# First version of a hand-synchronised DLRM tower: embedding gathers, pairwise dot products and a three-layer MLP on five engines

A Trainium2 kernel in raw Bass, reviewed for correctness before it was run.

## The reference

~~~python
import numpy as np
import jax
import jax.numpy as jnp
def _softmax(x, axis=-1):
    return jax.nn.softmax(x, axis=axis)
def _gelu(x):
    return jax.nn.gelu(x, approximate=True)
def _silu(x):
    return jax.nn.silu(x)
def _sigmoid(x):
    return jax.nn.sigmoid(x)
def _layernorm(x, axis=-1, eps=1e-05):
    m = jnp.mean(x, axis=axis, keepdims=True)
    v = jnp.var(x, axis=axis, keepdims=True)
    return (x - m) / jnp.sqrt(v + eps)
def _scatter_add(tgt, idx, src, axis=0):
    return tgt.at[idx].add(src)
def _segment_sum(src, seg, n):
    return jax.ops.segment_sum(src, seg, n)
kernel_name = 'mk_dlrm_tower_d1_rec_r8_e0dba3'
def setup_inputs(seed: int=0):
    np.random.seed(seed)
    _w = jnp.asarray
    def _rec_inputs():
        import jax
        import jax.numpy as jnp
        _tk = jax.random.key(seed)
        ids = jnp.stack([jax.random.randint(jax.random.fold_in(_tk, 200 + f), (512,), 0, v, jnp.int32) for f, v in enumerate([125000, 1000, 1250, 1250, 12500, 1000, 1250, 12500, 1000, 12500, 1250, 12500, 12500, 12500, 12500, 12500, 12500, 1000, 1000, 1000, 1000, 1000, 1000, 1000, 1000, 1000])], axis=1)
        tbl_0 = 0.05 * jax.random.normal(jax.random.fold_in(_tk, 500 + 0), (125000, 128), jnp.float32)
        tbl_1 = 0.05 * jax.random.normal(jax.random.fold_in(_tk, 500 + 1), (1000, 128), jnp.float32)
        tbl_2 = 0.05 * jax.random.normal(jax.random.fold_in(_tk, 500 + 2), (1250, 128), jnp.float32)
        tbl_3 = 0.05 * jax.random.normal(jax.random.fold_in(_tk, 500 + 3), (1250, 128), jnp.float32)
        tbl_4 = 0.05 * jax.random.normal(jax.random.fold_in(_tk, 500 + 4), (12500, 128), jnp.float32)
        tbl_5 = 0.05 * jax.random.normal(jax.random.fold_in(_tk, 500 + 5), (1000, 128), jnp.float32)
        tbl_6 = 0.05 * jax.random.normal(jax.random.fold_in(_tk, 500 + 6), (1250, 128), jnp.float32)
        tbl_7 = 0.05 * jax.random.normal(jax.random.fold_in(_tk, 500 + 7), (12500, 128), jnp.float32)
        tbl_8 = 0.05 * jax.random.normal(jax.random.fold_in(_tk, 500 + 8), (1000, 128), jnp.float32)
        tbl_9 = 0.05 * jax.random.normal(jax.random.fold_in(_tk, 500 + 9), (12500, 128), jnp.float32)
        tbl_10 = 0.05 * jax.random.normal(jax.random.fold_in(_tk, 500 + 10), (1250, 128), jnp.float32)
        tbl_11 = 0.05 * jax.random.normal(jax.random.fold_in(_tk, 500 + 11), (12500, 128), jnp.float32)
        tbl_12 = 0.05 * jax.random.normal(jax.random.fold_in(_tk, 500 + 12), (12500, 128), jnp.float32)
        tbl_13 = 0.05 * jax.random.normal(jax.random.fold_in(_tk, 500 + 13), (12500, 128), jnp.float32)
        tbl_14 = 0.05 * jax.random.normal(jax.random.fold_in(_tk, 500 + 14), (12500, 128), jnp.float32)
        tbl_15 = 0.05 * jax.random.normal(jax.random.fold_in(_tk, 500 + 15), (12500, 128), jnp.float32)
        tbl_16 = 0.05 * jax.random.normal(jax.random.fold_in(_tk, 500 + 16), (12500, 128), jnp.float32)
        tbl_17 = 0.05 * jax.random.normal(jax.random.fold_in(_tk, 500 + 17), (1000, 128), jnp.float32)
        tbl_18 = 0.05 * jax.random.normal(jax.random.fold_in(_tk, 500 + 18), (1000, 128), jnp.float32)
        tbl_19 = 0.05 * jax.random.normal(jax.random.fold_in(_tk, 500 + 19), (1000, 128), jnp.float32)
        tbl_20 = 0.05 * jax.random.normal(jax.random.fold_in(_tk, 500 + 20), (1000, 128), jnp.float32)
        tbl_21 = 0.05 * jax.random.normal(jax.random.fold_in(_tk, 500 + 21), (1000, 128), jnp.float32)
        tbl_22 = 0.05 * jax.random.normal(jax.random.fold_in(_tk, 500 + 22), (1000, 128), jnp.float32)
        tbl_23 = 0.05 * jax.random.normal(jax.random.fold_in(_tk, 500 + 23), (1000, 128), jnp.float32)
        tbl_24 = 0.05 * jax.random.normal(jax.random.fold_in(_tk, 500 + 24), (1000, 128), jnp.float32)
        tbl_25 = 0.05 * jax.random.normal(jax.random.fold_in(_tk, 500 + 25), (1000, 128), jnp.float32)
        _rk = jax.random.fold_in(_tk, 7)
        r_dense_features = -0.000520686 + 1.00062 * jax.random.normal(jax.random.fold_in(_rk, 101), (512, 128), jnp.float32)
        W_top1 = 0.0405887 * jax.random.normal(jax.random.fold_in(_tk, 801), (607, 512), jnp.float32)
        W_top2 = 0.0441942 * jax.random.normal(jax.random.fold_in(_tk, 802), (512, 256), jnp.float32)
        W_top3 = 0.0625 * jax.random.normal(jax.random.fold_in(_tk, 803), (256, 1), jnp.float32)
        b_top1 = jnp.zeros((512,), jnp.float32)
        b_top2 = jnp.zeros((256,), jnp.float32)
        return (r_dense_features, ids, tbl_0, tbl_1, tbl_2, tbl_3, tbl_4, tbl_5, tbl_6, tbl_7, tbl_8, tbl_9, tbl_10, tbl_11, tbl_12, tbl_13, tbl_14, tbl_15, tbl_16, tbl_17, tbl_18, tbl_19, tbl_20, tbl_21, tbl_22, tbl_23, tbl_24, tbl_25, W_top1, b_top1, W_top2, b_top2, W_top3)
    r_dense_features, ids, tbl_0, tbl_1, tbl_2, tbl_3, tbl_4, tbl_5, tbl_6, tbl_7, tbl_8, tbl_9, tbl_10, tbl_11, tbl_12, tbl_13, tbl_14, tbl_15, tbl_16, tbl_17, tbl_18, tbl_19, tbl_20, tbl_21, tbl_22, tbl_23, tbl_24, tbl_25, W_top1, b_top1, W_top2, b_top2, W_top3 = _rec_inputs()
    def _L0_rec_setup():
        import jax, jax.numpy as jnp
        import numpy as np
        B, F, D = (2048, 26, 128)
        key = jax.random.key(seed)
        k1, k2 = jax.random.split(key)
        dense_features = jax.random.normal(k1, (B, D), dtype=jnp.float32)
        sparse_values = jax.random.normal(k2, (B, F, D), dtype=jnp.float32)
        return {'dense_features': dense_features, 'sparse_values': sparse_values}
    _L0_rec_all = _L0_rec_setup()
    _L0_rec_in = {k: v for k, v in _L0_rec_all.items() if k in ()}
    del _L0_rec_all
    return {'r_dense_features': r_dense_features, 'ids': ids, 'tbl_0': tbl_0, 'tbl_1': tbl_1, 'tbl_2': tbl_2, 'tbl_3': tbl_3, 'tbl_4': tbl_4, 'tbl_5': tbl_5, 'tbl_6': tbl_6, 'tbl_7': tbl_7, 'tbl_8': tbl_8, 'tbl_9': tbl_9, 'tbl_10': tbl_10, 'tbl_11': tbl_11, 'tbl_12': tbl_12, 'tbl_13': tbl_13, 'tbl_14': tbl_14, 'tbl_15': tbl_15, 'tbl_16': tbl_16, 'tbl_17': tbl_17, 'tbl_18': tbl_18, 'tbl_19': tbl_19, 'tbl_20': tbl_20, 'tbl_21': tbl_21, 'tbl_22': tbl_22, 'tbl_23': tbl_23, 'tbl_24': tbl_24, 'tbl_25': tbl_25, 'W_top1': W_top1, 'b_top1': b_top1, 'W_top2': W_top2, 'b_top2': b_top2, 'W_top3': W_top3}
def reference(r_dense_features, ids, tbl_0, tbl_1, tbl_2, tbl_3, tbl_4, tbl_5, tbl_6, tbl_7, tbl_8, tbl_9, tbl_10, tbl_11, tbl_12, tbl_13, tbl_14, tbl_15, tbl_16, tbl_17, tbl_18, tbl_19, tbl_20, tbl_21, tbl_22, tbl_23, tbl_24, tbl_25, W_top1, b_top1, W_top2, b_top2, W_top3):
    import jax
    import jax.numpy as jnp
    def _L0_rec_ref(dense_features, sparse_values):
        import jax, jax.numpy as jnp
        import numpy as np
        B, F, D = (2048, 26, 128)
        sd = jnp.einsum('bfd,bd->bf', sparse_values, dense_features)
        ss = jnp.einsum('bfd,bgd->bfg', sparse_values, sparse_values)
        iu, ju = jnp.triu_indices(F, k=1)
        pairs = ss[:, iu, ju]
        return jnp.concatenate([dense_features, sd, pairs], axis=1)
    e = jnp.stack([tbl_0[ids[:, 0]], tbl_1[ids[:, 1]], tbl_2[ids[:, 2]], tbl_3[ids[:, 3]], tbl_4[ids[:, 4]], tbl_5[ids[:, 5]], tbl_6[ids[:, 6]], tbl_7[ids[:, 7]], tbl_8[ids[:, 8]], tbl_9[ids[:, 9]], tbl_10[ids[:, 10]], tbl_11[ids[:, 11]], tbl_12[ids[:, 12]], tbl_13[ids[:, 13]], tbl_14[ids[:, 14]], tbl_15[ids[:, 15]], tbl_16[ids[:, 16]], tbl_17[ids[:, 17]], tbl_18[ids[:, 18]], tbl_19[ids[:, 19]], tbl_20[ids[:, 20]], tbl_21[ids[:, 21]], tbl_22[ids[:, 22]], tbl_23[ids[:, 23]], tbl_24[ids[:, 24]], tbl_25[ids[:, 25]]], axis=1)
    z = _L0_rec_ref(r_dense_features, e)
    z = z.reshape(z.shape[0], -1)
    h = jnp.concatenate([z, r_dense_features], axis=1)
    h = jnp.maximum(h @ W_top1 + b_top1, 0.0)
    h = jnp.maximum(h @ W_top2 + b_top2, 0.0)
    y = h @ W_top3
    return y
_drawn_inputs = setup_inputs
def setup_inputs(seed=0):
    import zlib
    import numpy as np
    out = dict(_drawn_inputs(seed))
    spreads = {'b_top1': (0.0, 0.1), 'b_top2': (0.0, 0.1)}
    factors = {}
    for name, (base, spread) in spreads.items():
        noise = np.random.default_rng([zlib.crc32(name.encode()), seed]).standard_normal(out[name].shape)
        drawn = base * np.exp(spread * noise) if base else spread * noise
        out[name] = jnp.asarray(drawn.astype(out[name].dtype))
    for name, factor in factors.items():
        out[name] = (out[name] * factor).astype(out[name].dtype)
    return out
~~~

## The kernel

A first version; none has passed the check yet.

The kernel processes the batch of 512 in four tiles of 128. It gathers 26 embedding rows per sample, transposes them, and forms each sample's Gram matrix with small matmuls that write the four 32-partition quadrants of PSUM. Two rounds of transposes turn the Gram entries into columns over the batch, in a padded order of 384 rows; `W_top1` is loaded in the same order, with zeros under the padding. The MLP then runs with features on partitions, and VectorE and ScalarE share the PSUM evacuation by bank parity under explicit semaphores.

~~~python
from contextlib import ExitStack
import numpy as np
import concourse.bass as bass
from concourse import mybir
F32 = mybir.dt.float32
I32 = mybir.dt.int32
U32 = mybir.dt.uint32
ALU = mybir.AluOpType
ACT = mybir.ActivationFunctionType
P = 128
PER_BANK = 4
QUADRANT = 32
GROUPS = P // QUADRANT
def column_groups(slots):
    out, place = [], 0
    for first, count in [(0, 2), (2, 2)] + [(c, 4) for c in range(4, slots - 3, 4)] + [(slots - 3, 2)]:
        rows = slots - 1 - first
        out.append((first, count, first + 1, rows, place))
        place += count * rows
    return out, place
def build_dlrm_tower(nc, dense, ids, tables, w_top1, b_top1, w_top2, b_top2, w_top3, out):
    B, D = dense.shape
    F = ids.shape[1]
    H1, H2 = w_top2.shape
    TILES = B // P
    HALVES = 2
    SLOTS = F + 1
    LOTS = -(-SLOTS // PER_BANK)
    QUADS = P // GROUPS
    PER_GRAM_BANK = QUADS // 2
    BLOCKS, PAIR_ROWS = column_groups(SLOTS)
    CHUNKS = PAIR_ROWS // P
    M1, M2 = H1 // P, H2 // P
    assert D == P and B % (P * HALVES) == 0 and PAIR_ROWS % P == 0 and H1 % P == 0 and H2 % P == 0
    assert PER_GRAM_BANK * QUADRANT == 512 and M1 * P == 512
    PAIRS0 = D
    DENSE1 = PAIRS0 + SLOTS * (SLOTS - 1) // 2
    assert w_top1.shape[0] == DENSE1 + D
    def lot(k):
        return range(PER_BANK * k, min(PER_BANK * (k + 1), SLOTS))
    weight_runs = []
    for first, count, _, rows, place in BLOCKS:
        for i in range(count):
            c = first + i
            src = PAIRS0 + sum(SLOTS - 1 - k for k in range(c))
            dst, n = place + i * rows + i, rows - i
            while n:
                m = min(n, P - dst % P)
                weight_runs.append((src, dst, m))
                src, dst, n = src + m, dst + m, n - m
    dense_v = dense.rearrange("(p t) d -> p t d", t=TILES)
    ids_v = ids.rearrange("(p t) f -> p t f", t=TILES)
    out_v = out.rearrange("(p t) o -> p (t o)", t=TILES)
    with ExitStack() as ctx:
        def sb(name, shape, dt=F32):
            return ctx.enter_context(nc.sbuf_tensor(name, shape, dt))
        def ps(name, shape):
            return ctx.enter_context(nc.psum_tensor(name, shape, F32))
        def sem(name):
            return ctx.enter_context(nc.semaphore(name))
        ident = sb("ident", [P, P])
        index = sb("index", [P, TILES, F], I32)
        rows = sb("rows", [P, HALVES, SLOTS, D])
        feat = sb("feat", [P, HALVES, P, QUADRANT])
        dense_t = sb("dense_t", [P, HALVES, P])
        gram = sb("gram", [P, SLOTS - 1, QUADS])
        pairs = sb("pairs", [QUADS, GROUPS, PAIR_ROWS])
        pairs_t = sb("pairs_t", [P, CHUNKS, P])
        h1 = sb("h1", [P, M1, P])
        h2 = sb("h2", [P, M2, P])
        w1_pairs = sb("w1_pairs", [P, CHUNKS, H1])
        w1_dense = sb("w1_dense", [P, 2, H1])
        w2 = sb("w2", [P, M1, H2])
        vectors = sb("vectors", [M1 + 2 * M2, P])
        columns = sb("columns", [P, M1 + 2 * M2])
        scores = sb("scores", [P, TILES])
        turned = ps("turned", [P, 2, PER_BANK, P])
        gram_ps = ps("gram_ps", [P, 2, PER_GRAM_BANK, QUADRANT])
        quads_ps = ps("quads_ps", [P, 2, PER_BANK, P])
        late = ps("late", [P, 512])
        h1_ps = ps("h1_ps", [P, M1, P])
        pairs_ps = late[:, 0:CHUNKS * P].rearrange("p (c b) -> p c b", c=CHUNKS)
        h2_ps = late[:, 0:M2 * P].rearrange("p (m b) -> p m b", m=M2)
        score_ps = late[:, 0:1]
        index_loaded = sem("index_loaded")
        dense_loaded = [sem(f"dense_loaded{h}") for h in range(HALVES)]
        lot_gathered = [[sem(f"lot_gathered{h}_{k}") for k in range(LOTS)] for h in range(HALVES)]
        w1_pairs_loaded = sem("w1_pairs_loaded")
        w1_dense_loaded = sem("w1_dense_loaded")
        w2_loaded = sem("w2_loaded")
        vectors_loaded = sem("vectors_loaded")
        ident_zeroed = sem("ident_zeroed")
        ident_ready = sem("ident_ready")
        w1_zeroed = sem("w1_zeroed")
        gram_zeroed = sem("gram_zeroed")
        columns_turned = sem("columns_turned")
        columns_ready = sem("columns_ready")
        lot_turned = sem("lot_turned")
        lot_even_kept = sem("lot_even_kept")
        lot_odd_kept = sem("lot_odd_kept")
        gram_made = sem("gram_made")
        gram_kept0 = sem("gram_kept0")
        gram_kept1 = sem("gram_kept1")
        quads_turned = sem("quads_turned")
        quads_even_kept = sem("quads_even_kept")
        quads_odd_kept = sem("quads_odd_kept")
        pairs_turned = sem("pairs_turned")
        pairs_kept = sem("pairs_kept")
        h1_made = sem("h1_made")
        h1_kept = sem("h1_kept")
        h2_made = sem("h2_made")
        h2_kept = sem("h2_kept")
        score_made = sem("score_made")
        score_kept = sem("score_kept")
        stored = sem("stored")
        block = ctx.enter_context(nc.Block())
        EVEN, ODD = (LOTS + 1) // 2, LOTS // 2
        bank_blocks = [[b for b in BLOCKS if b[0] // PER_BANK == k] for k in range(-(-(SLOTS - 1) // PER_BANK))]
        BANKS = len(bank_blocks)
        EVEN_B, ODD_B = (BANKS + 1) // 2, BANKS // 2
        def keep_lot(copy, half, k):
            s = lot(k)
            return copy(feat[:, half, :, s[0]:s[-1] + 1].rearrange("d b s -> d s b"),
                        turned[:, k % 2, 0:len(s), :])
        def keep_gram(copy, k):
            q = slice(PER_GRAM_BANK * k, PER_GRAM_BANK * (k + 1))
            return copy(gram[:, :, q].rearrange("p c q -> p q c"), gram_ps[:, k, :, 0:SLOTS - 1])
        def keep_quads(copy, k):
            for first, count, row, n, place in bank_blocks[k]:
                src = quads_ps[0:QUADS, k % 2, first % PER_BANK:first % PER_BANK + count, :]
                src = src.rearrange("q c (j s) -> q c j s", j=GROUPS)[:, :, :, row:row + n]
                dst = pairs[:, :, place:place + count * n].rearrange("q j (c s) -> q c j s", c=count)
                last = copy(dst, src)
            return last
        @block.sync
        def _(sp):
            sp.dma_start(index[:], ids_v).then_inc(index_loaded, 16)
            for half in range(HALVES):
                sp.dma_start(rows[:, half, 0, :], dense_v[:, half, :]).then_inc(dense_loaded[half], 16)
            vec = [(b_top1, M1), (b_top2, M2), (w_top3, M2)]
            at = 0
            for v, m in vec:
                src = v.rearrange("(m p) o -> m (p o)", m=m) if len(v.shape) == 2 else v.rearrange("(m p) -> m p", m=m)
                sp.dma_start(vectors[at:at + m, :], src).then_inc(vectors_loaded, 16)
                at += m
            sp.wait_ge(w1_zeroed, 1)
            for src, dst, n in weight_runs:
                sp.dma_start(w1_pairs[dst % P:dst % P + n, dst // P, :],
                             w_top1[src:src + n, :]).then_inc(w1_pairs_loaded, 16)
            for tile in range(HALVES, TILES):
                sp.wait_ge(lot_turned, LOTS * (tile - HALVES) + 1)
                sp.dma_start(rows[:, tile % HALVES, 0, :],
                             dense_v[:, tile, :]).then_inc(dense_loaded[tile % HALVES], 16)
            sp.wait_ge(score_kept, TILES)
            sp.dma_start(out_v, scores[:]).then_inc(stored, 16)
            sp.wait_ge(stored, 16)
        @block.gpsimd
        def _(pool):
            pool.wait_ge(ident_zeroed, 1)
            nc.gpsimd.affine_select(out=ident[:], in_=ident[:], compare_op=ALU.not_equal, fill=1.0, base=0,
                                    pattern=[[-1, P]], channel_multiplier=1).then_inc(ident_ready, 1)
            pool.wait_ge(index_loaded, 16)
            for tile in range(TILES):
                for f in range(F):
                    k = (f + 1) // PER_BANK
                    if tile >= HALVES and (f == 0 or (f + 1) % PER_BANK == 0):
                        pool.wait_ge(lot_turned, LOTS * (tile - HALVES) + k + 1)
                    nc.gpsimd.indirect_dma_start(
                        out=rows[:, tile % HALVES, f + 1, :], out_offset=None, in_=tables[f],
                        in_offset=bass.IndirectOffsetOnAxis(ap=index[:, tile, f:f + 1].bitcast(U32), axis=0),
                    ).then_inc(lot_gathered[tile % HALVES][k], 16)
        @block.tensor
        def _(pe):
            pe.wait_ge(ident_ready, 1)
            pe.wait_ge(vectors_loaded, 48)
            n = M1 + 2 * M2
            pe.transpose(late[:, 0:n], vectors[:], ident[0:n, 0:n]).then_inc(columns_turned, 1)
            for tile in range(TILES):
                half, turn = tile % HALVES, tile // HALVES
                for k in range(LOTS):
                    if k == 0:
                        pe.wait_ge(dense_loaded[half], 16 * (turn + 1))
                    gathers = len([s for s in lot(k) if s > 0])
                    pe.wait_ge(lot_gathered[half][k], 16 * gathers * (turn + 1))
                    if k >= 2:
                        pe.wait_ge([lot_even_kept, lot_odd_kept][k % 2], [EVEN, ODD][k % 2] * tile + k // 2)
                    else:
                        pe.wait_ge([lot_even_kept, lot_odd_kept][k % 2], [EVEN, ODD][k % 2] * tile)
                    for s in lot(k):
                        mm = pe.transpose(turned[:, k % 2, s % PER_BANK, :], rows[:, half, s, :], ident[:])
                    mm.then_inc(lot_turned, 1)
                pe.wait_ge(lot_even_kept, EVEN * (tile + 1))
                pe.wait_ge(lot_odd_kept, ODD * (tile + 1))
                if tile == 0:
                    pe.wait_ge(gram_zeroed, 1)
                for bank, kept in enumerate([gram_kept0, gram_kept1]):
                    pe.wait_ge(kept, tile)
                    for q in range(PER_GRAM_BANK):
                        for j in range(GROUPS):
                            f = feat[:, half, QUADS * j + PER_GRAM_BANK * bank + q, 0:SLOTS]
                            mm = pe.matmul(gram_ps[QUADRANT * j:QUADRANT * j + SLOTS, bank, q, 0:SLOTS], f, f,
                                           start=True, stop=True)
                    mm.then_inc(gram_made, 1)
                pe.wait_ge(gram_kept0, tile + 1)
                pe.wait_ge(gram_kept1, tile + 1)
                for k in range(BANKS):
                    kept, per = [(quads_even_kept, EVEN_B), (quads_odd_kept, ODD_B)][k % 2]
                    pe.wait_ge(kept, per * tile + k // 2)
                    for c in range(PER_BANK * k, min(PER_BANK * (k + 1), SLOTS - 1)):
                        mm = pe.transpose(quads_ps[0:QUADS, k % 2, c % PER_BANK, :], gram[:, c, :], ident[:])
                    mm.then_inc(quads_turned, 1)
                pe.wait_ge(quads_even_kept, EVEN_B * (tile + 1))
                pe.wait_ge(quads_odd_kept, ODD_B * (tile + 1))
                if tile == 0:
                    pe.wait_ge(columns_ready, 1)
                pe.wait_ge(score_kept, tile)
                for c in range(CHUNKS):
                    for j in range(GROUPS):
                        mm = pe.transpose(pairs_ps[:, c, QUADS * j:QUADS * (j + 1)],
                                          pairs[:, j, P * c:P * (c + 1)], ident[0:QUADS, 0:QUADS])
                mm.then_inc(pairs_turned, 1)
                if tile == 0:
                    pe.wait_ge(w1_dense_loaded, 32)
                    pe.wait_ge(w1_pairs_loaded, 16 * len(weight_runs))
                    pe.wait_ge(w2_loaded, 16)
                pe.wait_ge(pairs_kept, tile + 1)
                for m in range(M1):
                    for c in range(2):
                        pe.matmul(h1_ps[:, m, :], w1_dense[:, c, P * m:P * (m + 1)], dense_t[:, half, :],
                                  start=(c == 0), stop=False)
                    for c in range(CHUNKS):
                        mm = pe.matmul(h1_ps[:, m, :], w1_pairs[:, c, P * m:P * (m + 1)], pairs_t[:, c, :],
                                       start=False, stop=(c == CHUNKS - 1))
                mm.then_inc(h1_made, 1)
                pe.wait_ge(h1_kept, tile + 1)
                for m in range(M2):
                    for c in range(M1):
                        mm = pe.matmul(h2_ps[:, m, :], w2[:, c, P * m:P * (m + 1)], h1[:, c, :],
                                       start=(c == 0), stop=(c == M1 - 1))
                mm.then_inc(h2_made, 1)
                pe.wait_ge(h2_kept, tile + 1)
                for c in range(M2):
                    mm = pe.matmul(score_ps, h2[:, c, :], columns[:, M1 + M2 + c:M1 + M2 + c + 1],
                                   start=(c == 0), stop=(c == M2 - 1))
                mm.then_inc(score_made, 1)
        @block.vector
        def _(dve):
            nc.vector.memset(ident[:], 0.0).then_inc(ident_zeroed, 1)
            nc.vector.memset(w1_pairs[:], 0.0).then_inc(w1_zeroed, 1)
            nc.vector.memset(gram_ps[:], 0.0).then_inc(gram_zeroed, 1)
            dve.wait_ge(columns_turned, 1)
            nc.vector.tensor_copy(columns[:], late[:, 0:M1 + 2 * M2]).then_inc(columns_ready, 1)
            for tile in range(TILES):
                half = tile % HALVES
                for k in range(0, LOTS, 2):
                    dve.wait_ge(lot_turned, LOTS * tile + k + 1)
                    if tile >= HALVES and k == 0:
                        dve.wait_ge(gram_made, 2 * (tile - HALVES + 1))
                        dve.wait_ge(h1_made, tile - HALVES + 1)
                    if k == 0:
                        nc.vector.tensor_copy(dense_t[:, half, :], turned[:, 0, 0, :])
                    keep_lot(nc.vector.tensor_copy, half, k).then_inc(lot_even_kept, 1)
                dve.wait_ge(gram_made, 2 * tile + 1)
                if tile:
                    dve.wait_ge(quads_turned, BANKS * tile)
                keep_gram(nc.vector.tensor_copy, 0).then_inc(gram_kept0, 1)
                for k in range(0, BANKS, 2):
                    dve.wait_ge(quads_turned, BANKS * tile + k + 1)
                    if tile and k == 0:
                        dve.wait_ge(pairs_turned, tile)
                    keep_quads(nc.vector.tensor_copy, k).then_inc(quads_even_kept, 1)
                dve.wait_ge(pairs_turned, tile + 1)
                if tile:
                    dve.wait_ge(h1_made, tile)
                nc.vector.tensor_copy(pairs_t[:], pairs_ps).then_inc(pairs_kept, 1)
                dve.wait_ge(h2_made, tile + 1)
                if tile:
                    dve.wait_ge(score_made, tile)
                for m in range(M2):
                    last = nc.vector.tensor_scalar(h2[:, m, :], h2_ps[:, m, :], columns[:, M1 + m:M1 + m + 1], 0.0,
                                                   ALU.add, ALU.max)
                last.then_inc(h2_kept, 1)
                dve.wait_ge(score_made, tile + 1)
                nc.vector.tensor_copy(scores[:, tile:tile + 1], score_ps).then_inc(score_kept, 1)
        @block.scalar
        def _(act):
            for c, first in enumerate([0, DENSE1]):
                act.dma_start(w1_dense[:, c, :], w_top1[first:first + D, :]).then_inc(w1_dense_loaded, 16)
            act.dma_start(w2[:], w_top2.rearrange("(c p) n -> p c n", p=P)).then_inc(w2_loaded, 16)
            for tile in range(TILES):
                half = tile % HALVES
                for k in range(1, LOTS, 2):
                    act.wait_ge(lot_turned, LOTS * tile + k + 1)
                    if tile >= HALVES and k == 1:
                        act.wait_ge(gram_made, 2 * (tile - HALVES + 1))
                    keep_lot(nc.scalar.copy, half, k).then_inc(lot_odd_kept, 1)
                act.wait_ge(gram_made, 2 * tile + 2)
                if tile:
                    act.wait_ge(quads_turned, BANKS * tile)
                keep_gram(nc.scalar.copy, 1).then_inc(gram_kept1, 1)
                for k in range(1, BANKS, 2):
                    act.wait_ge(quads_turned, BANKS * tile + k + 1)
                    if tile and k == 1:
                        act.wait_ge(pairs_turned, tile)
                    keep_quads(nc.scalar.copy, k).then_inc(quads_odd_kept, 1)
                act.wait_ge(h1_made, tile + 1)
                if tile == 0:
                    act.wait_ge(columns_ready, 1)
                if tile:
                    act.wait_ge(h2_made, tile)
                for m in range(M1):
                    last = nc.scalar.activation(h1[:, m, :], h1_ps[:, m, :], ACT.Relu, bias=columns[:, m:m + 1])
                last.then_inc(h1_kept, 1)
def kernel(**inputs):
    import concourse.bacc as bacc
    from concourse.bass_utils import run_bass_kernel_spmd
    nc = bacc.Bacc("TRN2", target_bir_lowering=False, num_devices=1)
    arrays, aps = {}, {}
    for name, value in inputs.items():
        a = np.ascontiguousarray(value)
        arrays[f"in_{name}"] = a
        aps[name] = nc.dram_tensor(f"in_{name}", a.shape, mybir.dt.from_np(a.dtype), kind="ExternalInput").ap()
    batch, fields = inputs["ids"].shape
    out = nc.dram_tensor("scores_out", (batch, 1), F32, kind="ExternalOutput").ap()
    build_dlrm_tower(nc, aps["r_dense_features"], aps["ids"], [aps[f"tbl_{f}"] for f in range(fields)],
                     aps["W_top1"], aps["b_top1"], aps["W_top2"], aps["b_top2"], aps["W_top3"], out)
    r = run_bass_kernel_spmd(nc, [arrays], core_ids=[0])
    return r.results[0]["scores_out"]
~~~

## The check

The check is the build for the chip, then a run in the instruction-level simulator with its race detector on. The run must end, and the outputs must be finite and agree with the reference within bounds. The ways it can end:

A. it passes
B. a data race: two accesses to the same memory (SBUF, PSUM or DRAM) that nothing orders, a PSUM bank conflict among them
C. a semaphore race: a wait that different increments can meet, or an increment or clear that is not ordered with a wait and can change what the wait sees
D. deadlock or hang: instructions wait on each other for ever, whether the build finds the cycle, the simulator stops, or the run times out
E. NaN or inf turns up in an output or on the way
F. wrong values: finite, but they differ from the reference by more than the check allows
G. a read of memory that was never written or still holds another tile's data, or an access out of bounds
H. the build refuses the kernel: no space, an operand or instruction that the hardware rules do not allow, or a check of the builder such as low-precision accumulation
I. the chip stops the program with an error

## The review, before the run

Sizes: TILES 4, SLOTS 27, LOTS 7, EVEN/ODD 4/3, BANKS 7, EVEN_B/ODD_B 4/3.

**Layout.** `column_groups(27)` yields places 0, 52, 100, 188, 260, 316, 356, 380 and a total of 384, so CHUNKS is 3. Column c lands at `place + i*rows + i` with length 26−c. Sources start at 128 and follow the reference's triu order; DENSE1 is 479. Two runs cross a chunk boundary (at 128 and 256), which gives 28 DMAs, and PE waits for `16 * len(weight_runs)`. Padding entries meet zero weights and hold finite Gram values. Sample order b = 32j + 16·bank + q agrees through `gram`, `quads_ps`, `pairs_ps` and `dense_t`. The `(p t)` split is the same for ids, dense and out.

**Space.** PSUM is 2+2+2+1+1 = 8 banks, an exact fit. SBUF needs about 90 KB per partition.

**rows.** A refill waits for `lot_turned >= LOTS*(tile-HALVES)+k+1`, so PE has finished reading that lot. The same wait keeps second-turn increments of `lot_gathered` and `dense_loaded` from meeting first-turn waits. Lots 0 and 6 have three gathers and the rest four, as `gathers` counts.

**turned.** Lot k needs `4*tile + k//2` (even) or `3*tile + k//2` (odd) evacuations. VectorE reads only bank 0 and ScalarE only bank 1. The unsignalled `dense_t` copy precedes the signalled lot-0 copy on the same in-order engine.

**feat, dense_t.** Overwriting a half waits for `gram_made >= 2*(tile-1)`, and for `dense_t` also `h1_made >= tile-1`. VectorE and ScalarE write disjoint columns of `feat`, and likewise of `gram` and `pairs`.

**gram_ps.** The matmuls write 27 of each 32 partitions, while `keep_gram` reads all 128. The memset supplies the other five and PE waits for `gram_zeroed`. The Trainium skill's PSUM page says `first_mm` clears bits and not data, and that inactive partitions keep their data. The zeros therefore survive all tiles, and no NaN enters the identity transposes. Each output is a single start/stop matmul, so clearing a neighbour's bits costs nothing.

**gram, quads_ps, pairs.** `gram` is rewritten after `quads_turned >= 7*tile`, and `pairs` after `pairs_turned >= tile`. The `quads_ps` waits mirror those of `turned`. Bank 0 has two blocks and signals on the second copy.

**late.** Four users share the bank, chained by `columns_ready`, `pairs_kept`, `h2_kept` and `score_kept`. PE waits for each before its next write.

**h1_ps.** Four accumulation groups share the bank but run one after another, each opening with `start=(c == 0)`. A later start leaves finished data alone. PE waits for `h1_kept` before moving on.

**columns.** VectorE reads in `tensor_scalar` what it wrote itself. PE's wait on `columns_ready`, followed by `pairs_turned` and `h2_made`, orders the two.

**Deadlock.** All compute engines follow lots, Gram, quads, pairs, h1, h2, score. No wait asks for a later stage of the same tile. SP's weight loads need only `w1_zeroed`, an early VectorE memset. Waits for 0 in tile 0 pass at once.

**Semaphores.** Each compute semaphore has one incrementing engine. DMA semaphores shared by several transfers are waited at full totals (48, 32, 448, 16·gathers).

**Numerics.** Everything is fp32. Biases are per partition, and the padded slots of `feat` (27 to 31) are never read.

**Least trusted place.** `gram_ps[QUADRANT * j:QUADRANT * j + SLOTS, bank, q, 0:SLOTS]` starts at partition 96 for j = 3 and gives no explicit tile position. The skill's TensorE page allows column tiles at 0/32/64/96, taken from the output's start partition, and 27 columns fit a 32-wide tile. A builder that does not derive position 96 by itself would refuse it. Next is the `keep_quads` copy, with three free dimensions on ScalarE, which should encode. No ordering or arithmetic fault remains open.

Chances: A 0.71, B 0.06, C 0.02, D 0.03, E 0.02, F 0.03, G 0.02, H 0.10, I 0.01.

Forecast: A

## The result

The version passed the check.

## Why

The pass is one run of the whole kernel. No part was removed and no earlier version is shown, so each slip below is read from the code and marked as not run.

**Unwritten Gram partitions.** Each Gram matmul writes 27 of 32 partitions in its quadrant, through `gram_ps[QUADRANT * j:QUADRANT * j + SLOTS, bank, q, 0:SLOTS]`. `keep_gram` copies all 128 partitions, and the next transposes take all 128 of `gram[:, c, :]` as input. The remaining five per quadrant hold the zeros of `nc.vector.memset(gram_ps[:], 0.0).then_inc(gram_zeroed, 1)`, and PE waits for `gram_zeroed` in tile 0. The Trainium skill's PSUM page says that opening a group clears the written-bits and leaves unwritten bytes alone, so one memset serves four tiles. Without it, `keep_gram` would read PSUM that nothing wrote. Which report would come first is not run.

**Padded pair order.** The blocks add up to 384 rows, three chunks of 128. Column c sits at `place + i * rows + i`, and the i entries ahead of it are padding. `sp.wait_ge(w1_zeroed, 1)` puts the 28 weight DMAs after the memset of `w1_pairs`, so the memset cannot erase a loaded weight. No DMA writes a padding row, which therefore keeps weight zero, and the padding values are finite Gram entries. Dropping the `+ i` in `dst` while keeping the length would pair weights with the wrong products and give finite wrong values (not run).

**Buffers refilled by DMA.** A refill of `rows` waits for `LOTS * (tile - HALVES) + k + 1` on `lot_turned`. For tile 2 and lot 0 that is 1, reached when the PE has transposed tile 0's lot 0. The same wait means the PE has already passed its earlier wait on `lot_gathered` or `dense_loaded`, so a later tile's increments cannot satisfy an earlier wait. Lots 0 and 6 have three gathers and the others four, and `16 * gathers * (turn + 1)` asks for the full total. A flat 64 would leave the PE waiting for ever at lot 0, since only 48 arrive on the first turn (not run).

**PSUM banks shared by engines.** VectorE evacuates bank 0 of `turned` and `quads_ps`, and ScalarE bank 1. PE returns to a bank only after the matching count: lot 2 needs `4*tile + 1` even copies, lot 3 needs `3*tile + 1` odd ones. Using one count for both parities would ask for the wrong number from tile 1 on, because there are four even lots and three odd (not run).

**The bank `late`.** The bias and `W_top3` columns, the pair transposes, h2 and the score follow each other through `columns_ready`, `pairs_kept`, `h2_kept` and `score_kept`. PE waits for each before it writes again. The wait `pe.wait_ge(score_kept, tile)` is not the sole guard of the score: by then the PE has also waited for that tile's `lot_even_kept`, `gram_kept0` and `quads_even_kept`, whose increments come from VectorE instructions after the score copy of the tile before. Omitting `pe.wait_ge(h2_kept, tile + 1)` would let the score matmuls read `h2` before it is written and overwrite `late` while VectorE still reads it (not run).

**Accumulation in `h1_ps`.** Four groups share one bank, and each opens with `start=(c == 0)` only after the group before it has ended. The bits cleared for finished columns are therefore not needed again. With the c loop outside the m loop, later starts would clear bits of open groups, and their next matmuls would overwrite partial sums (not run).

**Signal on the last copy only.** The `dense_t` copy, the first copy of quads bank 0 and all but the last h1 and h2 evacuation carry no increment. A later instruction of the same engine signals for them. The check accepted this.

The result does not tell which of these orderings had slack in the run, nor how near the values came to the bounds.

## On a chip

The skill's PSUM page reports, as measured on trn2, that partitions of a written quadrant beyond the matmul's output keep their data, so the zeroed Gram partitions should hold on a chip too. The unsignalled VectorE copies and `tensor_scalar` and the unsignalled ScalarE activations rely on a later instruction of the same engine completing after them; the skill calls these queues strict FIFO, but nothing shown tests these instructions on a chip. Rounding of the fp32 matmuls on silicon is likewise not shown.

## The review in hindsight

The forecast was right. The step that decided it was the `gram_ps` paragraph: it saw that the matmuls write 27 of 32 partitions while `keep_gram` reads all 128. It found the memset that supplies the rest and used the skill's rule that data survive a cleared bit to carry the zeros through every tile. The layout sums (384 rows, 28 runs, wait total 448) and the uneven gather counts closed other likely faults.

The place it trusted least, output partition 96 with no explicit tile position, was accepted by the builder. The 0.10 for H was reasonable caution, since the builder's handling could not be read from the kernel.

One step is thinner than the rest. The `dense_t` copy was closed with "the same in-order engine", which states order of issue where order of completion is what matters. The same pattern in the h1 and h2 loops was not listed. The check accepted all of them.

## What to carry to other kernels

When a matmul fills only part of a 32-partition quadrant and a later copy reads the whole quadrant, look for the write that supplies the remaining partitions and for the wait that puts it before the first matmul. When evacuation is split between two engines by bank parity, count even and odd shares separately; with an odd number of lots they differ. When several DMAs share a semaphore, check that every wait asks for the full total and that the next round's increments cannot satisfy an earlier wait, as here, where the next round is issued only after that wait has passed. In a padded layout, check that the padding's weights are zeroed before the weight DMAs and that the padding's data are finite.
